# Earlier decay broadcasts and rescheduled scan, mask and bias work across the PE, DVE and Pool streams of the pipelined step

A Trainium2 kernel in raw Bass, reviewed for correctness before it was run.

## The reference

~~~python
import numpy as np
import jax
import jax.numpy as jnp
def _softmax(x, axis=-1):
    return jax.nn.softmax(x, axis=axis)
def _gelu(x):
    return jax.nn.gelu(x, approximate=True)
def _silu(x):
    return jax.nn.silu(x)
def _sigmoid(x):
    return jax.nn.sigmoid(x)
def _layernorm(x, axis=-1, eps=1e-05):
    m = jnp.mean(x, axis=axis, keepdims=True)
    v = jnp.var(x, axis=axis, keepdims=True)
    return (x - m) / jnp.sqrt(v + eps)
def _scatter_add(tgt, idx, src, axis=0):
    return tgt.at[idx].add(src)
def _segment_sum(src, seg, n):
    return jax.ops.segment_sum(src, seg, n)
kernel_name = 'mk_recurrent_d1_jaxref_r8_b4e00b'
def setup_inputs(seed: int=0):
    np.random.seed(seed)
    _w = jnp.asarray
    def _L0_attn_setup():
        import jax, jax.numpy as jnp
        import numpy as np
        D_MODEL = 128
        STATE = 64
        HEADS = 8
        EXPAND = 2
        INNER = EXPAND * D_MODEL
        HEAD_DIM = INNER // HEADS
        PROJ_OUT = 2 * INNER + 2 * STATE + HEADS
        BATCH, SEQ = (2, 128)
        EPS = 1e-05
        def _layer_norm(x, gamma, beta):
            mu = jnp.mean(x, axis=-1, keepdims=True)
            xc = x - mu
            var = jnp.mean(xc * xc, axis=-1, keepdims=True)
            return xc * jax.lax.rsqrt(var + EPS) * gamma + beta
        def _mamba2(u, W_in, b_in, A_log, D_skip, dt_bias, W_out, b_out):
            B, L, _ = u.shape
            zxbcdt = u @ W_in + b_in
            z = zxbcdt[..., :INNER]
            xs = zxbcdt[..., INNER:2 * INNER].reshape(B, L, HEADS, HEAD_DIM)
            Bm = zxbcdt[..., 2 * INNER:2 * INNER + STATE]
            Cm = zxbcdt[..., 2 * INNER + STATE:2 * INNER + 2 * STATE]
            dt = jax.nn.softplus(zxbcdt[..., 2 * INNER + 2 * STATE:] + dt_bias)
            A = -jnp.exp(A_log)
            decay = jnp.exp(dt * A)
            dtx = dt[..., None] * xs
            def step(h, inp):
                dec_t, dtx_t, B_t, C_t = inp
                h = dec_t[:, :, None, None] * h + dtx_t[..., None] * B_t[:, None, None, :]
                y = jnp.einsum('bhpn,bn->bhp', h, C_t)
                return (h, y)
            h0 = jnp.zeros((B, HEADS, HEAD_DIM, STATE), u.dtype)
            scan_in = (jnp.moveaxis(decay, 1, 0), jnp.moveaxis(dtx, 1, 0), jnp.moveaxis(Bm, 1, 0), jnp.moveaxis(Cm, 1, 0))
            _, ys = jax.lax.scan(step, h0, scan_in)
            y = jnp.moveaxis(ys, 0, 1)
            y = y + D_skip[None, None, :, None] * xs
            y = y.reshape(B, L, INNER) * jax.nn.silu(z)
            return y @ W_out + b_out
        key = jax.random.key(seed)
        ks = jax.random.split(key, 6)
        g = lambda k, shape, sc: jax.random.normal(k, shape, jnp.float32) * sc
        return {'input_tensor': jax.random.normal(ks[0], (BATCH, SEQ, D_MODEL), jnp.float32), 'ln_gamma': jnp.ones((D_MODEL,), jnp.float32), 'ln_beta': jnp.zeros((D_MODEL,), jnp.float32), 'W_in': g(ks[1], (D_MODEL, PROJ_OUT), 0.02), 'b_in': jnp.zeros((PROJ_OUT,), jnp.float32), 'A_log': jnp.log(jnp.arange(1, HEADS + 1, dtype=jnp.float32)), 'D_skip': jnp.ones((HEADS,), jnp.float32), 'dt_bias': g(ks[2], (HEADS,), 0.1), 'W_out': g(ks[3], (INNER, D_MODEL), 0.02), 'b_out': jnp.zeros((D_MODEL,), jnp.float32)}
    _L0_attn_in = _L0_attn_setup()
    def _L0_ffn_setup():
        import jax, jax.numpy as jnp
        import numpy as np
        DIM = 128
        def _reference_tuple_inner(x, W_r, W_k, W_v, mu_r, mu_k):
            B, T, C = x.shape
            x_prev = jnp.concatenate([jnp.zeros((B, 1, C), x.dtype), x[:, :-1, :]], axis=1)
            xr = mu_r * x + (1.0 - mu_r) * x_prev
            xk = mu_k * x + (1.0 - mu_k) * x_prev
            r = jax.nn.sigmoid(jnp.einsum('btc,dc->btd', xr, W_r))
            k = jnp.einsum('btc,dc->btd', xk, W_k)
            k_act = jnp.square(jax.nn.relu(k))
            out = r * jnp.einsum('btc,dc->btd', k_act, W_v)
            new_state = x[:, -1, :]
            return (out, new_state)
        key = jax.random.key(seed)
        ks = jax.random.split(key, 6)
        B, T, C = (8, 256, DIM)
        x = jax.random.normal(ks[0], (B, T, C), dtype=jnp.float32)
        s = 1.0 / np.sqrt(C)
        W_r = jax.random.uniform(ks[1], (C, C), jnp.float32, -s, s)
        W_k = jax.random.uniform(ks[2], (C, C), jnp.float32, -s, s)
        W_v = jax.random.uniform(ks[3], (C, C), jnp.float32, -s, s)
        mu_r = jax.random.uniform(ks[4], (C,), jnp.float32)
        mu_k = jax.random.uniform(ks[5], (C,), jnp.float32)
        return {'x': x, 'W_r': W_r, 'W_k': W_k, 'W_v': W_v, 'mu_r': mu_r, 'mu_k': mu_k}
    _L0_ffn_in = _L0_ffn_setup()
    _d = {'L0_attn_input_tensor': _L0_attn_in['input_tensor'], 'L0_attn_ln_gamma': _L0_attn_in['ln_gamma'], 'L0_attn_ln_beta': _L0_attn_in['ln_beta'], 'L0_attn_W_in': _L0_attn_in['W_in'], 'L0_attn_b_in': _L0_attn_in['b_in'], 'L0_attn_A_log': _L0_attn_in['A_log'], 'L0_attn_D_skip': _L0_attn_in['D_skip'], 'L0_attn_dt_bias': _L0_attn_in['dt_bias'], 'L0_attn_W_out': _L0_attn_in['W_out'], 'L0_attn_b_out': _L0_attn_in['b_out'], 'L0_ffn_W_r': _L0_ffn_in['W_r'], 'L0_ffn_W_k': _L0_ffn_in['W_k'], 'L0_ffn_W_v': _L0_ffn_in['W_v'], 'L0_ffn_mu_r': _L0_ffn_in['mu_r'], 'L0_ffn_mu_k': _L0_ffn_in['mu_k']}
    _x0 = _d['L0_attn_input_tensor']
    _d['L0_attn_input_tensor'] = jax.random.normal(jax.random.fold_in(jax.random.key(seed), 1), (32, 256, 128), dtype=_x0.dtype)
    del _x0
    return _d
def reference(L0_attn_input_tensor, L0_attn_ln_gamma, L0_attn_ln_beta, L0_attn_W_in, L0_attn_b_in, L0_attn_A_log, L0_attn_D_skip, L0_attn_dt_bias, L0_attn_W_out, L0_attn_b_out, L0_ffn_W_r, L0_ffn_W_k, L0_ffn_W_v, L0_ffn_mu_r, L0_ffn_mu_k):
    def _L0_attn_ref(input_tensor, ln_gamma, ln_beta, W_in, b_in, A_log, D_skip, dt_bias, W_out, b_out):
        import jax, jax.numpy as jnp
        import numpy as np
        D_MODEL = 128
        STATE = 64
        HEADS = 8
        EXPAND = 2
        INNER = EXPAND * D_MODEL
        HEAD_DIM = INNER // HEADS
        PROJ_OUT = 2 * INNER + 2 * STATE + HEADS
        BATCH, SEQ = (2, 128)
        EPS = 1e-05
        def _layer_norm(x, gamma, beta):
            mu = jnp.mean(x, axis=-1, keepdims=True)
            xc = x - mu
            var = jnp.mean(xc * xc, axis=-1, keepdims=True)
            return xc * jax.lax.rsqrt(var + EPS) * gamma + beta
        def _mamba2(u, W_in, b_in, A_log, D_skip, dt_bias, W_out, b_out):
            B, L, _ = u.shape
            zxbcdt = u @ W_in + b_in
            z = zxbcdt[..., :INNER]
            xs = zxbcdt[..., INNER:2 * INNER].reshape(B, L, HEADS, HEAD_DIM)
            Bm = zxbcdt[..., 2 * INNER:2 * INNER + STATE]
            Cm = zxbcdt[..., 2 * INNER + STATE:2 * INNER + 2 * STATE]
            dt = jax.nn.softplus(zxbcdt[..., 2 * INNER + 2 * STATE:] + dt_bias)
            A = -jnp.exp(A_log)
            decay = jnp.exp(dt * A)
            dtx = dt[..., None] * xs
            def step(h, inp):
                dec_t, dtx_t, B_t, C_t = inp
                h = dec_t[:, :, None, None] * h + dtx_t[..., None] * B_t[:, None, None, :]
                y = jnp.einsum('bhpn,bn->bhp', h, C_t)
                return (h, y)
            h0 = jnp.zeros((B, HEADS, HEAD_DIM, STATE), u.dtype)
            scan_in = (jnp.moveaxis(decay, 1, 0), jnp.moveaxis(dtx, 1, 0), jnp.moveaxis(Bm, 1, 0), jnp.moveaxis(Cm, 1, 0))
            _, ys = jax.lax.scan(step, h0, scan_in)
            y = jnp.moveaxis(ys, 0, 1)
            y = y + D_skip[None, None, :, None] * xs
            y = y.reshape(B, L, INNER) * jax.nn.silu(z)
            return y @ W_out + b_out
        normed = _layer_norm(input_tensor, ln_gamma, ln_beta)
        out = _mamba2(normed, W_in, b_in, A_log, D_skip, dt_bias, W_out, b_out)
        return input_tensor + out
    def _L0_ffn_ref(x, W_r, W_k, W_v, mu_r, mu_k):
        import jax, jax.numpy as jnp
        import numpy as np
        DIM = 128
        def _reference_tuple_inner(x, W_r, W_k, W_v, mu_r, mu_k):
            B, T, C = x.shape
            x_prev = jnp.concatenate([jnp.zeros((B, 1, C), x.dtype), x[:, :-1, :]], axis=1)
            xr = mu_r * x + (1.0 - mu_r) * x_prev
            xk = mu_k * x + (1.0 - mu_k) * x_prev
            r = jax.nn.sigmoid(jnp.einsum('btc,dc->btd', xr, W_r))
            k = jnp.einsum('btc,dc->btd', xk, W_k)
            k_act = jnp.square(jax.nn.relu(k))
            out = r * jnp.einsum('btc,dc->btd', k_act, W_v)
            new_state = x[:, -1, :]
            return (out, new_state)
        return _reference_tuple_inner(x, W_r, W_k, W_v, mu_r, mu_k)[0]
    x = L0_attn_input_tensor
    xn = _layernorm(x, axis=-1)
    s = _L0_attn_ref(xn, L0_attn_ln_gamma, L0_attn_ln_beta, L0_attn_W_in, L0_attn_b_in, L0_attn_A_log, L0_attn_D_skip, L0_attn_dt_bias, L0_attn_W_out, L0_attn_b_out)
    g = _silu(_L0_ffn_ref(xn, L0_ffn_W_r, L0_ffn_W_k, L0_ffn_W_v, L0_ffn_mu_r, L0_ffn_mu_k))
    x = x + s * g
    return x
_drawn_inputs = setup_inputs
def setup_inputs(seed=0):
    import zlib
    import numpy as np
    out = dict(_drawn_inputs(seed))
    spreads = {'L0_attn_ln_gamma': (1.0, 0.6),
     'L0_attn_ln_beta': (0.0, 0.8),
     'L0_attn_b_in': (0.0, 0.8),
     'L0_attn_D_skip': (1.0, 0.6),
     'L0_attn_b_out': (0.0, 0.8)}
    factors = {'L0_attn_W_in': 8.0,
     'L0_attn_A_log': 8.0,
     'L0_attn_dt_bias': 8.0,
     'L0_attn_W_out': 8.0,
     'L0_ffn_W_r': 6.275,
     'L0_ffn_mu_r': 8.0}
    for name, (base, spread) in spreads.items():
        noise = np.random.default_rng([zlib.crc32(name.encode()), seed]).standard_normal(out[name].shape)
        drawn = base * np.exp(spread * noise) if base else spread * noise
        out[name] = jnp.asarray(drawn.astype(out[name].dtype))
    for name, factor in factors.items():
        out[name] = (out[name] * factor).astype(out[name].dtype)
    return out
~~~

## The kernel before

This version passed the check below.

Parts that the change does not touch are left out, as marked.

~~~python
from contextlib import ExitStack
import numpy as np
import concourse.bass as bass
from concourse import mybir
P = 128
F32 = mybir.dt.float32
BF16 = mybir.dt.bfloat16
ALU = mybir.AluOpType
ACT = mybir.ActivationFunctionType
BATCH, SEQ, D = 32, 256, 128
HEADS, HEAD_DIM, STATE = 8, 32, 64
INNER = HEADS * HEAD_DIM
TILES = 4
SEQS = TILES * P // SEQ
GROUPS = BATCH * SEQ // (TILES * P)
TOK = TILES * P
XD = INNER + HEADS
EPS = 1e-5
LOG1P_DEG = 9
SLOTS = 4
POOL_HEADS = (1, 3, 5)
DVE_HEADS = tuple(h for h in range(HEADS) if h not in POOL_HEADS)
HALVES = INNER // P
C_GAMMA, C_BETA, C_MUR, C_MUK, C_BZ, C_BBC, C_BXS, C_DSK, C_RESET = 0, 1, 2, 3, 4, 6, 7, 9, 11
NCOL = 12
R_BXD, R_DTB, R_ALOG, R_BOUT, R_DROW = 0, XD, XD + HEADS, XD + 2 * HEADS, XD + 2 * HEADS + D
NROW = XD + 3 * HEADS + D
W_Z, W_XD, W_BC, W_K, W_R, W_V, W_O = 0, INNER, INNER + XD, INNER + XD + P, INNER + XD + 2 * P, INNER + XD + 3 * P, INNER + XD + 4 * P
NW = W_O + HALVES * D
# ... lines 30 to 33 left out
def build(nc, x, weights, cols, rows, f32_consts, bf16_consts, out):
# ... lines 35 to 37 left out
    with ExitStack() as ctx:
        def sb(name, shape, dt=F32):
            return ctx.enter_context(nc.sbuf_tensor(name, shape, dt))
        def sem(name):
            return ctx.enter_context(nc.semaphore(name))
# ... lines 43 to 45 left out
        colc = sb("colc", [P, NCOL])
        rowc = sb("rowc", [P, NROW])
        fc = sb("fc", [P, TOK + P])
        eye4 = fc[:, 0:TOK]
# ... lines 50 to 70 left out
        xc = sb("xc", [P, TILES, D])
        xn = sb("xn", [P, TILES, D])
        uh = sb("uh", [P, TILES, D])
        xn_bias = pair("xn_bias", [P, TILES, D])
        xn_t = sb("xn_t", [P, SEQS, SEQ + 1])
        u_t = pair("u_t", [P, TOK])
# ... lines 77 to 114 left out
        front = [ctx.enter_context(nc.psum_tensor(f"front{i}", [P, 512], F32)) for i in range(3)]
        bcast = [ctx.enter_context(nc.psum_tensor(f"bcast{i}", [P, 512], F32)) for i in range(2)]
        y_ps = [ctx.enter_context(nc.psum_tensor(f"y_ps{i}", [P, 512], F32)) for i in range(2)]
        misc = ctx.enter_context(nc.psum_tensor("misc", [P, 512], F32))
# ... lines 119 to 125 left out
        xc_ready = sem("xc_ready")
        xn_ready = sem("xn_ready")
        xn_bias_ready = sem("xn_bias_ready")
        xnt_ps, ut_ps = sem("xnt_ps"), sem("ut_ps")
        xnt_ready, ut_ready = sem("xnt_ready"), sem("ut_ready")
# ... lines 131 to 167 left out
        out_ps = sem("out_ps")
        s_ready, s_gate_ready, final_ready = sem("s_ready"), sem("s_gate_ready"), sem("final_ready")
        def after(eng, semaphore, value):
            if not isinstance(value, int) or value > 0:
# ... lines 172 to 182 left out
        def _(sp):
            sp.dma_start(x_all[:, 0:TILES, :], x_tiles[:, 0:TILES, :]).then_inc(x_in[0], 16)
            sp.dma_start(colc[:, :], cols).then_inc(consts_in, 16)
            sp.dma_start(wraw[:, :], weights).then_inc(consts_in, 16)
            sp.dma_start(rowc[:, :], rows).then_inc(consts_in, 16)
            sp.dma_start(fc[:, :], f32_consts).then_inc(consts_in, 16)
            sp.dma_start(bc[:, :], bf16_consts).then_inc(consts_in, 16)
# ... lines 190 to 201 left out
        def _(pe):
# ... lines 203 to 208 left out
            mm(misc[:, P:P + XD], xc[:, 0, :], wraw[:, W_XD:W_XD + XD], start=True, stop=True).then_inc(setup_pe, 1)
            pe.wait_ge(setup_dve, 2)
            pe.wait_ge(setup_act, 1)
            def spread(b, p, h):
                after(pe, scan_done, b * 8 + (h - 1))
                mm(bcast[h % 2][:, :], sel_head[:, h, :], decay_rows[p][0:24, 0:TOK],
                   start=True, stop=True).then_inc(bcast_ps, 1)
            def apply_mask(b, p, h):
                if h in POOL_HEADS:
                    pe.wait_ge(mask_pool, b * len(POOL_HEADS) + (POOL_HEADS.index(h) + 1))
                else:
                    pe.wait_ge(mask_dve, b * len(DVE_HEADS) + (DVE_HEADS.index(h) + 1))
                q = 32 * (h % 4)
                for t in range(TILES):
                    last = mm(y_ps[h // 4][q:q + 32, t * P:(t + 1) * P], dtx[p][:, t, h * HEAD_DIM:(h + 1) * HEAD_DIM],
                              masks[:, h % SLOTS, t * P:(t + 1) * P], start=False, stop=True, skip_group_check=True)
                last.then_inc(y_done, 1)
            def step(s, p, full=False):
                f, b, o = (True, True, True) if full else (s < GROUPS, 1 <= s <= GROUPS, s >= 2)
                g, gb, go, pb = s, s - 1, s - 2, 1 - p
                if f:
                    pe.wait_ge(xn_ready, g * 8 + 8)
                    after(pe, r_tanh_ready, g)
                    for t in range(TILES):
                        last = nc.tensor.transpose(front[1][:, t * P:(t + 1) * P], uh[:, t, :], eye)
                    last.then_inc(ut_ps, 1)
                    after(pe, decays_ready, g * 2)
                    for t in range(TILES):
                        last = nc.tensor.transpose(front[0][:, t * P:(t + 1) * P], xn[:, t, :], eye)
                    last.then_inc(xnt_ps, 1)
                if b:
                    pe.wait_ge(rows_ready, gb + 1)
                    spread(gb, pb, 0)
                    spread(gb, pb, 1)
                if f:
                    pe.wait_ge(ut_ready, g + 1)
                    for t in range(TILES):
                        if t == 0:
                            after(pe, rows_ready, g)
                        elif t == 1:
                            pe.wait_ge(xnt_ready, g + 1)
                        elif t == 3:
                            pe.wait_ge(xs_taken, g * 4 + 1)
                        mm(front[(2 + t) % 3][:, 0:XD], u_t[p][:, t * P:(t + 1) * P], w_in[:, W_XD:W_XD + XD],
                           start=True, stop=True).then_inc(xs_ps, 1)
                if b:
                    after(pe, yz_ready, gb * 4)
                    for c in range(HALVES):
                        last = mm(y_ps[c][:, :], w_skip[:, c * P:(c + 1) * P], u_t[pb][:, :], start=True, stop=True,
                                  skip_group_check=True)
                    last.then_inc(skip_done, 1)
                    pe.wait_ge(dtx_ready, gb + 1)
                    apply_mask(gb, pb, 0)
                    spread(gb, pb, 2)
                if f:
                    for c in range(HALVES):
                        pe.wait_ge(xs_taken, g * 4 + 2 + c)
                        mm(front[c][:, :], w_in[:, W_Z + c * P:W_Z + (c + 1) * P], u_t[p][:, :],
                           start=True, stop=True).then_inc(z_ps, 1)
                if b:
                    apply_mask(gb, pb, 1)
                    spread(gb, pb, 3)
                if f:
                    pe.wait_ge(xs_taken, g * 4 + 4)
                    mm(front[2][:, :], w_in[:, W_BC:W_BC + P], u_t[p][:, :], start=True, stop=True).then_inc(bc_ps, 1)
                if o:
                    pe.wait_ge(yz_ready, go * 4 + 4)
                    pe.wait_ge(rkv_ready, s if full else min(s, GROUPS))
                    for t in range(TILES):
                        for c in range(HALVES):
                            last = mm(misc[:, t * P:(t + 1) * P], yz[:, c, t * P:(t + 1) * P], w_out[:, c * D:(c + 1) * D],
                                      start=(c == 0), stop=(c == HALVES - 1))
                    last.then_inc(out_ps, 1)
                if f:
                    pe.wait_ge(z_taken, g * 4 + 2)
                    pe.wait_ge(xk_ready, g + 1)
                    mm(front[0][:, :], wraw[:, W_K:W_K + P], xk_t[:, :, :], start=True, stop=True).then_inc(k_ps, 1)
                if b:
                    apply_mask(gb, pb, 2)
                    spread(gb, pb, 4)
                if f:
                    pe.wait_ge(z_taken, g * 4 + 4)
                    pe.wait_ge(bc_ready, g * 2 + 2)
                    for q in range(SEQS):
                        a = q * SEQ
                        mm(front[1 + q][:, 0:SEQ], b_t[:, a:a + P], c_t[:, a:a + SEQ], start=True, stop=True)
                        mm(front[1 + q][:, SEQ:SEQ + P], b_t[:, a + P:a + SEQ], c_t[:, a + P:a + SEQ],
                           start=True, stop=True).then_inc(g_ps, 1)
                if b:
                    if o:
                        pe.wait_ge(s_ready, go + 1)
                    for c in range(HALVES):
                        last = mm(misc[:, c * 2 * P:(c + 1) * 2 * P], sel_half[:, c, :], decay_rows[pb][0:24, TOK:TOK + SEQS * P],
                                  start=True, stop=True)
                    last.then_inc(p_ps, 1)
                    apply_mask(gb, pb, 3)
                    spread(gb, pb, 5)
                if f:
                    pe.wait_ge(k_relu_ready, g + 1)
                    pe.wait_ge(dt_parts_ready, g + 1)
                    for n, (mask, t0) in enumerate(((upto_b, 1), (after_b, 0))):
                        for part in range(3):
                            last = mm(front[0][:, n * 16:n * 16 + 16], mask, dt_a_parts[:, part, t0:TILES:2, :],
                                      start=(part == 0), stop=(part == 2))
                    last.then_inc(sums_ps, 1)
                if b:
                    pe.wait_ge(p_ready, gb + 1)
                    pe.wait_ge(dtx_r_ready, gb + 1)
                    pe.wait_ge(g_off_ready, gb * 2 + 2)
                    for c in range(HALVES):
                        for q in range(SEQS):
                            last = mm(misc[:, (c * SEQS + q) * P:(c * SEQS + q + 1) * P], dtx_r[pb][:, q, c * P:(c + 1) * P],
                                      g_off[pb][:, q, :], start=True, stop=True)
                    last.then_inc(off_ps, 1)
                if f:
                    pe.wait_ge(xr_ready, g + 1)
                    pe.wait_ge(g_diag_ready, g * 2 + 1)
                    pe.wait_ge(g_off_ready, g * 2 + 1)
                    for t in range(TILES):
                        last = mm(front[1][:, t * P:(t + 1) * P], xr_t[:, t // 2, (t % 2) * P:(t % 2 + 1) * P],
                                  wraw[:, W_R:W_R + P], start=True, stop=True)
                    last.then_inc(r_ps, 1)
                if b:
                    apply_mask(gb, pb, 4)
                    spread(gb, pb, 6)
                if f:
                    pe.wait_ge(g_diag_ready, g * 2 + 2)
                    pe.wait_ge(g_off_ready, g * 2 + 2)
                    pe.wait_ge(parts_ready, g + 1)
                    for t in range(TILES + SEQS):
                        last = nc.tensor.transpose(rows_ps[:, t * P:(t + 1) * P], decay_parts[:, t, :], eye_b)
                    last.then_inc(rows_done, 1)
                if b:
                    apply_mask(gb, pb, 5)
                    spread(gb, pb, 7)
                if f:
                    if b:
                        pe.wait_ge(off_ready, gb + 1)
                    pe.wait_ge(k_act_ready, g + 1)
                    for t in range(TILES):
                        last = mm(misc[:, t * P:(t + 1) * P], k_act[:, t * P:(t + 1) * P], wraw[:, W_V:W_V + P],
                                  start=True, stop=True)
                    last.then_inc(v_ps, 1)
                if b:
                    apply_mask(gb, pb, 6)
                    apply_mask(gb, pb, 7)
            steps(pe, step)
        @block.scalar
        def _(act):
            fn = nc.scalar.activation
            act.wait_ge(consts_in, 80)
            fn(neg_a[:, :], rowc[:, R_ALOG:R_ALOG + HEADS], ACT.Exp).then_inc(setup_act, 1)
            act.wait_ge(setup_dve, 2)
            def normalise(g):
                act.wait_ge(xc_ready, g * 2 + 2)
                after(act, xnt_ps, g)
                after(act, ut_ps, g)
                after(act, xn_bias_ready, g)
                for kind, dst in ((1, uh), (0, xn)):
                    for t in range(TILES):
                        fn(dst[:, t, :], xc[:, t, :], ACT.Copy, scale=rstd[:, kind, t:t + 1]).then_inc(xn_ready, 1)
            normalise(0)
            def step(s, p, full=False):
                n, f, b = (True,) * 3 if full else (s + 1 < GROUPS, s < GROUPS, 1 <= s <= GROUPS)
                g, gb = s, s - 1
                if f:
                    pe_xn = front[0][:, :].rearrange("p (q t) -> p q t", q=SEQS)
                    act.wait_ge(ut_ps, g + 1)
                    after(act, skip_done, g - 1)
                    fn(u_t[p][:, :], front[1][:, :], ACT.Copy).then_inc(ut_ready, 1)
                    act.wait_ge(xnt_ps, g + 1)
                    after(act, xk_ready, g)
                    fn(xn_t[:, :, 1:SEQ + 1], pe_xn, ACT.Copy).then_inc(xnt_ready, 1)
                    act.wait_ge(xs_taken, g * 4 + 4)
                    after(act, dt_ready, g)
                    fn(dt_abs[:, :, :], xs_dt[:, :, INNER:XD], ACT.Abs).then_inc(dt_abs_ready, 1)
                    act.wait_ge(dt_abs_ready, g + 1)
                    fn(dt_exp[:, :, :], dt_abs[:, :, :], ACT.Exp, scale=-1.0).then_inc(dt_exp_ready, 1)
# ... lines 387 to 419 left out
                    act.wait_ge(rows_done, g + 1)
                    after(act, bcast_ps, (g - 1) * 8)
                    after(act, p_ps, g - 1)
                    fn(decay_rows[p][:, :], rows_ps, ACT.Copy).then_inc(rows_ready, 1)
                if n:
                    normalise(g + 1)
                if f:
                    act.wait_ge(rkv_ready, g + 1)
                    after(act, gate4_ready, g)
                    fn(rkv_tanh[:, :], rkv[:, :], ACT.Tanh, scale=0.25).then_inc(rkv_tanh_ready, 1)
            steps(act, step)
        @block.gpsimd
        def _(pool):
            tt = nc.gpsimd.tensor_tensor
            nc.gpsimd.memset(xn_t[:, :, 0:1], 0.0)
            nc.gpsimd.memset(zeros[:, :, :], 0.0)
            nc.gpsimd.memset(decay_parts[:, :, 24:32], 0.0)
            nc.gpsimd.memset(minus_half[:, :, :], -0.5).then_inc(setup_pool, 1)
            pool.wait_ge(setup_pool, 1)
            pool.wait_ge(consts_in, 80)
            def per_tile(column):
                return column.unsqueeze(2).to_broadcast([P, TILES, D])
            def normalise(g):
                pool.wait_ge(var_ready, g * 2 + 2)
                at = bass.ds(g * TILES, TILES)
                after(pool, xn_ready, g * 8)
                tt(rstd[:, :, :], variances[:, :, :], minus_half[:, :, :], ALU.pow).then_inc(xc_ready, 1)
                tt(xc[:, :, :], x_all[:, at, :], per_tile(mean[:, :]), ALU.subtract).then_inc(xc_ready, 1)
            def mask_head(b, p, h):
                pool.wait_ge(scan_done, b * 8 + h + 1)
                tt(masks[:, h % SLOTS, :], masks[:, h % SLOTS, :], g_diag[p][:, :, :].rearrange("p t i -> p (t i)"),
                   ALU.mult).then_inc(mask_pool, 1)
            pool.wait_ge(setup_dve, 2)
            normalise(0)
            def step(s, p, full=False):
                n, f, b, o = (True,) * 4 if full else (s + 1 < GROUPS, s < GROUPS, 1 <= s <= GROUPS, s >= 2)
                g, gb, go, pb = s, s - 1, s - 2, 1 - p
                if f:
                    pool.wait_ge(xnt_ready, g + 1)
                    after(pool, xk_ready, g)
                    tt(diff[:, :, :], xn_t[:, :, 1:SEQ + 1], xn_t[:, :, 0:SEQ], ALU.subtract).then_inc(diff_ready, 1)
                if b:
                    mask_head(gb, pb, 1)
                if f:
                    pool.wait_ge(xn_ready, g * 8 + 8)
                    after(pool, s_ready, g - 1)
                    tt(xn_bias[p][:, :, :], xn[:, :, :], rowc[:, R_BOUT:R_BOUT + D].unsqueeze(1).to_broadcast([P, TILES, D]),
                       ALU.add).then_inc(xn_bias_ready, 1)
                if b:
                    mask_head(gb, pb, 3)
                if n:
                    normalise(g + 1)
                if f:
                    pool.wait_ge(decays_ready, g * 2 + 2)
                    after(pool, rows_done, g)
                    wide, part = decays[:, 0:TILES + SEQS, :], decay_parts
                    tt(part[:, :, 0:8], wide, zeros[:, :, :], ALU.add).then_inc(split_chain, 1)
                    pool.wait_ge(split_chain, g * 3 + 1)
                    tt(decays_rest[:, :, :], wide, part[:, :, 0:8], ALU.subtract).then_inc(split_chain, 1)
                    pool.wait_ge(split_chain, g * 3 + 2)
                    tt(part[:, :, 8:16], decays_rest[:, :, :], zeros[:, :, :], ALU.add).then_inc(split_chain, 1)
                    pool.wait_ge(split_chain, g * 3 + 3)
                    tt(part[:, :, 16:24], decays_rest[:, :, :], part[:, :, 8:16], ALU.subtract).then_inc(parts_ready, 1)
                if b:
                    mask_head(gb, pb, 5)
                if f:
                    pool.wait_ge(dt_ready, g + 1)
                    after(pool, y_done, (g - 1) * 8)
                    for t in range(TILES):
                        last = tt(dtx[p][:, t, :].rearrange("p (h e) -> p h e", h=HEADS),
                                  xs_dt[:, t, 0:INNER].rearrange("p (h e) -> p h e", h=HEADS),
                                  dt[:, t, :].unsqueeze(2).to_broadcast([P, HEADS, HEAD_DIM]), ALU.mult)
                    last.then_inc(dtx_ready, 1)
                if o:
                    pool.wait_ge(s_ready, go + 1)
                    pool.wait_ge(gate4_ready, go + 1)
                    after(pool, final_ready, go)
                    tt(s_gate[:, :], s_out[:, :], gate4[p][:, :], ALU.mult).then_inc(s_gate_ready, 1)
                if f:
                    pool.wait_ge(dtx_ready, g + 1)
                    after(pool, off_ps, g - 1)
                    for q in range(SEQS):
                        last = tt(dtx_r[p][:, q, :].rearrange("p (h e) -> p h e", h=HEADS),
                                  dtx[p][:, 2 * q, :].rearrange("p (h e) -> p h e", h=HEADS),
                                  decays[:, TILES + SEQS + q, :].unsqueeze(2).to_broadcast([P, HEADS, HEAD_DIM]), ALU.mult)
                    last.then_inc(dtx_r_ready, 1)
            steps(pool, step)
        @block.vector
        def _(dve):
            v = nc.vector
            dve.wait_ge(consts_in, 80)
            v.tensor_copy(xc[:, 0, :], colc[:, C_BETA:C_BETA + 1].to_broadcast([P, P])).then_inc(setup_dve, 1)
            v.tensor_scalar(w_in[:, :], wraw[:, 0:W_K], colc[:, C_GAMMA:C_GAMMA + 1], None, ALU.mult).then_inc(dt_chain, 1)
            v.tensor_scalar(w_out[:, :], wraw[:, W_O:W_O + HALVES * D], 0.5, None, ALU.mult)
            dve.wait_ge(dt_chain, 1)
            v.tensor_tensor(w_skip[:, :].rearrange("p (h e) -> p h e", h=HEADS),
                            w_in[:, W_XD:W_XD + INNER].rearrange("p (h e) -> p h e", h=HEADS),
                            rowc[:, R_DROW:R_DROW + HEADS].unsqueeze(2).to_broadcast([P, HEADS, HEAD_DIM]), ALU.mult)
            dve.wait_ge(setup_pe, 1)
            v.tensor_tensor(bias_col[:, :], misc[:, 0:5], colc[:, C_BZ:C_BZ + 5], ALU.add).then_inc(dt_chain, 1)
            v.tensor_tensor(bias_xd[:, :], misc[:, P:P + XD], rowc[:, R_BXD:R_BXD + XD], ALU.add).then_inc(dt_chain, 1)
            dve.wait_ge(dt_chain, 3)
            v.tensor_scalar(half_bias[:, :], bias_col[:, 0:2], 0.5, None, ALU.mult)
            v.tensor_tensor(bias_col[:, 3:5], bias_col[:, 3:5], colc[:, C_DSK:C_DSK + 2], ALU.mult)
            v.tensor_tensor(bias_xd[:, INNER:XD], bias_xd[:, INNER:XD], rowc[:, R_DTB:R_DTB + HEADS], ALU.add)
            dve.wait_ge(setup_act, 1)
            v.tensor_scalar(neg_a[:, :], neg_a[:, :], -1.0, None, ALU.mult).then_inc(setup_dve, 1)
            dve.wait_ge(setup_dve, 2)
            SETUP = 3
# ... lines 529 to 534 left out
            def norm_gaps(g):
                dve.wait_ge(norm_chain, g * 9 + 4)
                v.tensor_tensor(m_gap[:, :], m_even, m_odd, ALU.subtract).then_inc(norm_chain, 1)
                v.tensor_tensor(q_sum[:, :], q_even, q_odd, ALU.add).then_inc(norm_chain, 1)
            def norm_mean(g):
                dve.wait_ge(norm_chain, g * 9 + 6)
                after(dve, xc_ready, g * 2)
                v.scalar_tensor_tensor(out=mean[:, :], in0=m_gap[:, :], scalar=-0.5, in1=m_even,
                                       op0=ALU.mult, op1=ALU.add).then_inc(norm_chain, 1)
                v.tensor_tensor(m_gap2[:, :], m_gap[:, :], m_gap[:, :], ALU.mult).then_inc(norm_chain, 1)
            def norm_deviations(g):
                dve.wait_ge(norm_chain, g * 9 + 8)
                v.scalar_tensor_tensor(out=q_all[:, :], in0=m_gap2[:, :], scalar=D / 4.0, in1=q_sum[:, :],
                                       op0=ALU.mult, op1=ALU.add).then_inc(norm_chain, 1)
            def norm_variances(g):
                dve.wait_ge(norm_chain, g * 9 + 9)
                v.tensor_scalar(variances[:, 0, :], q_all[:, :], 1.0 / D, EPS, ALU.mult, ALU.add).then_inc(var_ready, 1)
                v.tensor_scalar(variances[:, 1, :], q_all[:, :], (1.0 + EPS) / D, EPS * EPS, ALU.mult, ALU.add).then_inc(var_ready, 1)
            def scan(b, h):
                dve.wait_ge(bcast_ps, b * 8 + h + 1)
                after(dve, y_done, b * 8 + (h + 1 - SLOTS))
                v.tensor_tensor_scan(masks[:, h % SLOTS, :], bcast[h % 2][:, :], eye4, 0.0, ALU.mult, ALU.add).then_inc(scan_done, 1)
            def mask_head(b, p, h):
                dve.wait_ge(scan_done, b * 8 + h + 1)
                v.tensor_tensor(masks[:, h % SLOTS, :], masks[:, h % SLOTS, :],
                                g_diag[p][:, :, :].rearrange("p t i -> p (t i)"), ALU.mult).then_inc(mask_dve, 1)
            def take_xs(g, t):
                dve.wait_ge(xs_ps, g * 4 + t + 1)
                if t == 0:
                    after(dve, dtx_ready, g)
                v.tensor_tensor(xs_dt[:, t, :], front[(2 + t) % 3][:, 0:XD], bias_xd[:, :], ALU.add).then_inc(xs_taken, 1)
            def log1p(g, k):
                done = LOG1P_DEG - k
# ... lines 568 to 571 left out
                else:
                    dve.wait_ge(dt_chain, g * 13 + (SETUP + done))
                    v.scalar_tensor_tensor(out=q, in0=poly[:, (k + 1) % 2, :, :], scalar=coef[k], in1=e,
                                           op0=ALU.add, op1=ALU.mult).then_inc(dt_chain, 1)
            def dt_value(g):
                dve.wait_ge(dt_chain, g * 13 + (SETUP + 10))
                v.scalar_tensor_tensor(out=dt[:, :, :], in0=xs_dt[:, :, INNER:XD], scalar=0.0, in1=poly[:, 0, :, :],
                                       op0=ALU.max, op1=ALU.add).then_inc(dt_ready, 1)
            def dt_decay(g):
                dve.wait_ge(dt_ready, g + 1)
                after(dve, decays_ready, g * 2)
                v.tensor_tensor(dt_a[:, :, :], dt[:, :, :], neg_a[:, :].unsqueeze(1).to_broadcast([P, TILES, HEADS]),
                                ALU.mult).then_inc(dt_a_ready, 1)
            def dt_part(g, n):
# ... lines 586 to 598 left out
            def take_g(g, p, q):
                dve.wait_ge(g_ps, g * 2 + q + 1)
                if q == 0:
                    after(dve, mask_pool, (g - 1) * len(POOL_HEADS))
                diagonal = front[1 + q][:, :].rearrange("p (t i) -> p t i", i=SEQ)[:, :, 0:P]
                v.tensor_tensor(g_diag[p][:, 2 * q:2 * q + 2, :], diagonal, causal.unsqueeze(1).to_broadcast([P, 2, P]),
                                ALU.mult).then_inc(g_diag_ready, 1)
            def silu_z(g, p, c):
                dve.wait_ge(z_taken, g * 4 + 2 * c + 2)
                v.scalar_tensor_tensor(out=z_silu2[p][:, c, :], in0=z_tanh[:, c, :], scalar=1.0, in1=z_t[:, c, :],
                                       op0=ALU.add, op1=ALU.mult).then_inc(z_done, 1)
            def mix(g, mu, dst, done, used):
                dve.wait_ge(diff_ready, g + 1)
                after(dve, used, g)
                v.scalar_tensor_tensor(out=dst[:, :, :], in0=diff[:, :, :], scalar=colc[:, mu:mu + 1], in1=xn_t[:, :, 0:SEQ],
                                       op0=ALU.mult, op1=ALU.add).then_inc(done, 1)
            def read_y(b, p):
                dve.wait_ge(y_done, b * 8 + 8)
                after(dve, out_ps, b)
                for c in range(HALVES):
                    y = y_ps[c][:, :].rearrange("p (q a i) -> p q a i", q=SEQS, a=2)
                    z = z_silu2[p][:, c, :].rearrange("p (q a i) -> p q a i", q=SEQS, a=2)
                    dst = yz[:, c, :].rearrange("p (q a i) -> p q a i", q=SEQS, a=2)
                    v.scalar_tensor_tensor(out=y_sum[:, c, :, :], in0=y[:, :, 1, :], scalar=bias_col[:, 3 + c:4 + c],
                                           in1=y_off[:, c, :, :], op0=ALU.add, op1=ALU.add).then_inc(y_chain, 1)
                    v.scalar_tensor_tensor(out=dst[:, :, 0, :], in0=y[:, :, 0, :], scalar=bias_col[:, 3 + c:4 + c],
                                           in1=z[:, :, 0, :], op0=ALU.add, op1=ALU.mult).then_inc(yz_ready, 1)
                    dve.wait_ge(y_chain, b * 2 + c + 1)
                    v.tensor_tensor(dst[:, :, 1, :], y_sum[:, c, :, :], z[:, :, 1, :], ALU.mult).then_inc(yz_ready, 1)
            for t in range(TILES):
                norm_stats(0, 0, t)
            norm_gaps(0)
            norm_mean(0)
            norm_deviations(0)
            norm_variances(0)
            def step(s, p, full=False):
                n, f, b, o = (True,) * 4 if full else (s + 1 < GROUPS, s < GROUPS, 1 <= s <= GROUPS, s >= 2)
                g, gb, go, pb = s, s - 1, s - 2, 1 - p
                if b:
                    scan(gb, 0)
                    mask_head(gb, pb, 0)
                    scan(gb, 1)
                if f:
                    for t in range(TILES):
                        take_xs(g, t)
                    mix(g, C_MUK, xk_t, xk_ready, k_ps)
                if b:
                    scan(gb, 2)
                if f:
                    log1p(g, 9)
                if n:
                    norm_stats(g + 1, 1 - p, 0)
                if f:
                    log1p(g, 8)
                if n:
                    norm_stats(g + 1, 1 - p, 1)
                if f:
                    log1p(g, 7)
                if n:
                    norm_stats(g + 1, 1 - p, 2)
                if f:
                    log1p(g, 6)
                if n:
                    norm_stats(g + 1, 1 - p, 3)
                if f:
                    log1p(g, 5)
                if b:
                    mask_head(gb, pb, 2)
                if f:
                    log1p(g, 4)
                if n:
                    norm_gaps(g + 1)
                if f:
                    log1p(g, 3)
                if n:
                    norm_mean(g + 1)
                if f:
                    log1p(g, 2)
                if n:
                    norm_deviations(g + 1)
                if f:
                    log1p(g, 1)
                if n:
                    norm_variances(g + 1)
                if f:
                    log1p(g, 0)
                if b:
                    scan(gb, 3)
                if f:
                    dt_value(g)
                    mix(g, C_MUR, xr_t, xr_ready, r_ps)
                    dt_decay(g)
                if o:
                    dve.wait_ge(out_ps, go + 1)
                    dve.wait_ge(xn_bias_ready, go + 1)
                    after(dve, s_gate_ready, go)
                    v.tensor_tensor(s_out[:, :], misc[:, :], xn_bias[p][:, :, :].rearrange("p t d -> p (t d)"),
                                    ALU.add).then_inc(s_ready, 1)
                if f:
                    dt_part(g, 0)
                    silu_z(g, p, 0)
                    dt_part(g, 1)
                if b:
                    scan(gb, 4)
                if f:
                    dt_part(g, 2)
                    take_g(g, p, 0)
                    dt_part(g, 3)
                    take_g(g, p, 1)
                if b:
                    mask_head(gb, pb, 4)
                    scan(gb, 5)
                if f:
                    silu_z(g, p, 1)
                if b:
                    dve.wait_ge(off_ps, gb + 1)
                    dve.wait_ge(p_ready, gb + 1)
                    v.tensor_tensor(y_off[:, :, :, :].rearrange("p c q i -> p (c q i)"), misc[:, :],
                                    p_bc[:, :, :, :].rearrange("p c q i -> p (c q i)"), ALU.mult).then_inc(off_ready, 1)
                    scan(gb, 6)
                    mask_head(gb, pb, 6)
                    scan(gb, 7)
                    mask_head(gb, pb, 7)
                if f:
                    dve.wait_ge(v_ps, g + 1)
                    dve.wait_ge(r_tanh_ready, g + 1)
                    after(dve, rkv_tanh_ready, g)
                    after(dve, gate4_ready, g)
                    v.scalar_tensor_tensor(out=rkv[:, :], in0=r_tanh[:, :], scalar=1.0, in1=misc[:, :],
                                           op0=ALU.add, op1=ALU.mult).then_inc(rkv_ready, 1)
                if o:
                    dve.wait_ge(s_gate_ready, go + 1)
                    at = bass.ds(go * TILES, TILES)
                    x_o = x_all[:, at, :]
                    v.scalar_tensor_tensor(out=x_o, in0=s_gate[:, :].rearrange("p (t d) -> p t d", d=D), scalar=0.25, in1=x_o,
                                           op0=ALU.mult, op1=ALU.add).then_inc(final_ready, 1)
                if b:
                    dve.wait_ge(off_ready, gb + 1)
                    read_y(gb, pb)
                if f:
                    dve.wait_ge(rkv_tanh_ready, g + 1)
                    after(dve, s_gate_ready, g - 1)
                    v.scalar_tensor_tensor(out=gate4[p][:, :], in0=rkv_tanh[:, :], scalar=1.0, in1=rkv[:, :],
                                           op0=ALU.add, op1=ALU.mult).then_inc(gate4_ready, 1)
            steps(dve, step)
def constants():
    k, m = np.indices((P, P))
    f32 = np.concatenate([np.tile(np.eye(P), (1, TILES)), k <= m], axis=1).astype(np.float32)
    row = np.arange(P)[:, None]
    real = row < 24
    head_of = np.where(real, row % HEADS, -1)
    sel_head = np.concatenate([np.repeat(head_of == h, P, axis=1) for h in range(HEADS)], axis=1)
    sel_half = head_of == (np.arange(INNER) // HEAD_DIM)[None, :]
    b16 = np.concatenate([k == m, k <= m, k > m, sel_head, sel_half], axis=1)
    return f32, b16.astype(mybir.dt.np(BF16))
def kernel(L0_attn_input_tensor, L0_attn_ln_gamma, L0_attn_ln_beta, L0_attn_W_in, L0_attn_b_in, L0_attn_A_log, L0_attn_D_skip,
           L0_attn_dt_bias, L0_attn_W_out, L0_attn_b_out, L0_ffn_W_r, L0_ffn_W_k, L0_ffn_W_v, L0_ffn_mu_r, L0_ffn_mu_k):
    import concourse.bacc as bacc
    from concourse.bass_utils import run_bass_kernel_spmd
    x = np.ascontiguousarray(np.asarray(L0_attn_input_tensor)).reshape(BATCH * SEQ, D)
    w_in, b_in = np.asarray(L0_attn_W_in), np.asarray(L0_attn_b_in)
    z, xs, bc_, dt = slice(0, INNER), slice(INNER, 2 * INNER), slice(2 * INNER, 2 * INNER + 2 * STATE), slice(2 * INNER + 2 * STATE, None)
    w_out = np.asarray(L0_attn_W_out)
    weights = np.concatenate([w_in[:, z], w_in[:, xs], w_in[:, dt], w_in[:, bc_], np.asarray(L0_ffn_W_k).T, np.asarray(L0_ffn_W_r).T,
                              np.asarray(L0_ffn_W_v).T] + [w_out[c * P:(c + 1) * P] for c in range(HALVES)], axis=1)
# ... lines 764 to 770 left out
    rows = np.tile(row[None, :], (P, 1))
# ... lines 772 to 775 left out
    args = [nc.dram_tensor(n, list(a.shape), mybir.dt.from_np(a.dtype), kind="ExternalInput").ap() for n, a in arrays.items()]
    out = nc.dram_tensor("out", [BATCH * SEQ, D], F32, kind="ExternalOutput").ap()
# ... lines 778 to 781 left out
~~~

## The change

The change issues the decay broadcasts of heads 2 to 7 earlier in the PE stream, so that a DVE scan finds its input ready instead of waiting behind an `apply_mask`. The DVE scans and head masks move forward to match, with scan 2 between the `take_xs` calls and `y_off` after scan 7. On Pool, the `xn_bias` sum moves behind the decay split so that mask 3 and the next normalise start sooner. All semaphore formulas stay as they were, since the order of heads within each stream is kept.

~~~diff
--- before.py
+++ after.py
@@ -248,30 +248,35 @@
                         elif t == 1:
                             pe.wait_ge(xnt_ready, g + 1)
                         elif t == 3:
                             pe.wait_ge(xs_taken, g * 4 + 1)
+                        if b and t == 2:
+                            spread(gb, pb, 2)
                         mm(front[(2 + t) % 3][:, 0:XD], u_t[p][:, t * P:(t + 1) * P], w_in[:, W_XD:W_XD + XD],
                            start=True, stop=True).then_inc(xs_ps, 1)
                 if b:
                     after(pe, yz_ready, gb * 4)
                     for c in range(HALVES):
                         last = mm(y_ps[c][:, :], w_skip[:, c * P:(c + 1) * P], u_t[pb][:, :], start=True, stop=True,
                                   skip_group_check=True)
                     last.then_inc(skip_done, 1)
+                    spread(gb, pb, 3)
                     pe.wait_ge(dtx_ready, gb + 1)
                     apply_mask(gb, pb, 0)
-                    spread(gb, pb, 2)
                 if f:
                     for c in range(HALVES):
                         pe.wait_ge(xs_taken, g * 4 + 2 + c)
                         mm(front[c][:, :], w_in[:, W_Z + c * P:W_Z + (c + 1) * P], u_t[p][:, :],
                            start=True, stop=True).then_inc(z_ps, 1)
                 if b:
+                    spread(gb, pb, 4)
                     apply_mask(gb, pb, 1)
-                    spread(gb, pb, 3)
                 if f:
                     pe.wait_ge(xs_taken, g * 4 + 4)
                     mm(front[2][:, :], w_in[:, W_BC:W_BC + P], u_t[p][:, :], start=True, stop=True).then_inc(bc_ps, 1)
+                if b:
+                    apply_mask(gb, pb, 2)
+                    spread(gb, pb, 5)
                 if o:
                     pe.wait_ge(yz_ready, go * 4 + 4)
                     pe.wait_ge(rkv_ready, s if full else min(s, GROUPS))
                     for t in range(TILES):
@@ -282,11 +287,8 @@
                 if f:
                     pe.wait_ge(z_taken, g * 4 + 2)
                     pe.wait_ge(xk_ready, g + 1)
                     mm(front[0][:, :], wraw[:, W_K:W_K + P], xk_t[:, :, :], start=True, stop=True).then_inc(k_ps, 1)
-                if b:
-                    apply_mask(gb, pb, 2)
-                    spread(gb, pb, 4)
                 if f:
                     pe.wait_ge(z_taken, g * 4 + 4)
                     pe.wait_ge(bc_ready, g * 2 + 2)
                     for q in range(SEQS):
@@ -300,10 +302,10 @@
                     for c in range(HALVES):
                         last = mm(misc[:, c * 2 * P:(c + 1) * 2 * P], sel_half[:, c, :], decay_rows[pb][0:24, TOK:TOK + SEQS * P],
                                   start=True, stop=True)
                     last.then_inc(p_ps, 1)
+                    spread(gb, pb, 6)
                     apply_mask(gb, pb, 3)
-                    spread(gb, pb, 5)
                 if f:
                     pe.wait_ge(k_relu_ready, g + 1)
                     pe.wait_ge(dt_parts_ready, g + 1)
                     for n, (mask, t0) in enumerate(((upto_b, 1), (after_b, 0))):
@@ -328,10 +330,10 @@
                         last = mm(front[1][:, t * P:(t + 1) * P], xr_t[:, t // 2, (t % 2) * P:(t % 2 + 1) * P],
                                   wraw[:, W_R:W_R + P], start=True, stop=True)
                     last.then_inc(r_ps, 1)
                 if b:
+                    spread(gb, pb, 7)
                     apply_mask(gb, pb, 4)
-                    spread(gb, pb, 6)
                 if f:
                     pe.wait_ge(g_diag_ready, g * 2 + 2)
                     pe.wait_ge(g_off_ready, g * 2 + 2)
                     pe.wait_ge(parts_ready, g + 1)
@@ -339,9 +341,8 @@
                         last = nc.tensor.transpose(rows_ps[:, t * P:(t + 1) * P], decay_parts[:, t, :], eye_b)
                     last.then_inc(rows_done, 1)
                 if b:
                     apply_mask(gb, pb, 5)
-                    spread(gb, pb, 7)
                 if f:
                     if b:
                         pe.wait_ge(off_ready, gb + 1)
                     pe.wait_ge(k_act_ready, g + 1)
@@ -459,13 +460,8 @@
                     after(pool, xk_ready, g)
                     tt(diff[:, :, :], xn_t[:, :, 1:SEQ + 1], xn_t[:, :, 0:SEQ], ALU.subtract).then_inc(diff_ready, 1)
                 if b:
                     mask_head(gb, pb, 1)
-                if f:
-                    pool.wait_ge(xn_ready, g * 8 + 8)
-                    after(pool, s_ready, g - 1)
-                    tt(xn_bias[p][:, :, :], xn[:, :, :], rowc[:, R_BOUT:R_BOUT + D].unsqueeze(1).to_broadcast([P, TILES, D]),
-                       ALU.add).then_inc(xn_bias_ready, 1)
                 if b:
                     mask_head(gb, pb, 3)
                 if n:
                     normalise(g + 1)
@@ -479,8 +475,13 @@
                     pool.wait_ge(split_chain, g * 3 + 2)
                     tt(part[:, :, 8:16], decays_rest[:, :, :], zeros[:, :, :], ALU.add).then_inc(split_chain, 1)
                     pool.wait_ge(split_chain, g * 3 + 3)
                     tt(part[:, :, 16:24], decays_rest[:, :, :], part[:, :, 8:16], ALU.subtract).then_inc(parts_ready, 1)
+                if f:
+                    pool.wait_ge(xn_ready, g * 8 + 8)
+                    after(pool, s_ready, g - 1)
+                    tt(xn_bias[p][:, :, :], xn[:, :, :], rowc[:, R_BOUT:R_BOUT + D].unsqueeze(1).to_broadcast([P, TILES, D]),
+                       ALU.add).then_inc(xn_bias_ready, 1)
                 if b:
                     mask_head(gb, pb, 5)
                 if f:
                     pool.wait_ge(dt_ready, g + 1)
@@ -638,13 +639,18 @@
                     scan(gb, 0)
                     mask_head(gb, pb, 0)
                     scan(gb, 1)
                 if f:
-                    for t in range(TILES):
-                        take_xs(g, t)
+                    take_xs(g, 0)
+                    take_xs(g, 1)
+                if b:
+                    scan(gb, 2)
+                if f:
+                    take_xs(g, 2)
+                    take_xs(g, 3)
                     mix(g, C_MUK, xk_t, xk_ready, k_ps)
                 if b:
-                    scan(gb, 2)
+                    scan(gb, 3)
                 if f:
                     log1p(g, 9)
                 if n:
                     norm_stats(g + 1, 1 - p, 0)
@@ -682,9 +688,9 @@
                     norm_variances(g + 1)
                 if f:
                     log1p(g, 0)
                 if b:
-                    scan(gb, 3)
+                    scan(gb, 4)
                 if f:
                     dt_value(g)
                     mix(g, C_MUR, xr_t, xr_ready, r_ps)
                     dt_decay(g)
@@ -698,27 +704,26 @@
                     dt_part(g, 0)
                     silu_z(g, p, 0)
                     dt_part(g, 1)
                 if b:
-                    scan(gb, 4)
+                    mask_head(gb, pb, 4)
                 if f:
                     dt_part(g, 2)
                     take_g(g, p, 0)
                     dt_part(g, 3)
                     take_g(g, p, 1)
                 if b:
-                    mask_head(gb, pb, 4)
                     scan(gb, 5)
                 if f:
                     silu_z(g, p, 1)
                 if b:
+                    scan(gb, 6)
+                    mask_head(gb, pb, 6)
+                    scan(gb, 7)
                     dve.wait_ge(off_ps, gb + 1)
                     dve.wait_ge(p_ready, gb + 1)
                     v.tensor_tensor(y_off[:, :, :, :].rearrange("p c q i -> p (c q i)"), misc[:, :],
                                     p_bc[:, :, :, :].rearrange("p c q i -> p (c q i)"), ALU.mult).then_inc(off_ready, 1)
-                    scan(gb, 6)
-                    mask_head(gb, pb, 6)
-                    scan(gb, 7)
                     mask_head(gb, pb, 7)
                 if f:
                     dve.wait_ge(v_ps, g + 1)
                     dve.wait_ge(r_tanh_ready, g + 1)
~~~

## The check

The check is the build for the chip, then a run in the instruction-level simulator with its race detector on. The run must end, and the outputs must be finite and agree with the reference within bounds. The ways it can end:

A. it passes
B. a data race: two accesses to the same memory (SBUF, PSUM or DRAM) that nothing orders, a PSUM bank conflict among them
C. a semaphore race: a wait that different increments can meet, or an increment or clear that is not ordered with a wait and can change what the wait sees
D. deadlock or hang: instructions wait on each other for ever, whether the build finds the cycle, the simulator stops, or the run times out
E. NaN or inf turns up in an output or on the way
F. wrong values: finite, but they differ from the reference by more than the check allows
G. a read of memory that was never written or still holds another tile's data, or an access out of bounds
H. the build refuses the kernel: no space, an operand or instruction that the hardware rules do not allow, or a check of the builder such as low-precision accumulation
I. the chip stops the program with an error

## The review, before the run

**Step kinds.** `GROUPS` is 32*256/512 = 16. From `f, b, o = ... (s < GROUPS, 1 <= s <= GROUPS, s >= 2)`, steps run 0 to 17. Step 0 has `f` only, step 1 has `f` and `b`, and steps 2 to 15 have all three. Step 16 has `b` and `o` without `f`, and step 17 has `o` only. Every moved line must hold for each kind.

**`bcast_ps` counts (least trusted).** `scan(b, h)` waits for `bcast_ps >= b*8+h+1`, so each group needs exactly eight spreads.
- Steps 1 to 15 issue spreads 0, 1, 2 (inside the xs loop), 3, 4, 5, 6, 7. That is eight, in order.
- At step 16 the new line `if b and t == 2: spread(gb, pb, 2)` sits inside `if f:` / `for t in range(TILES)`. With `f` false the loop is not emitted, so spread 2 is not emitted either.
- The old spread 2 stood in an `if b:` block after `apply_mask(gb, pb, 0)`. That line is removed and nothing replaces it in the drain step.
- On DVE, `scan(gb, 2)` is under its own `if b:`, so all eight scans are still emitted.

**Trace of step 16, gb = 15, base 120.**
- Spreads 0 and 1 bring `bcast_ps` to 121 and 122. Scans 0 and 1 run.
- Spread 3 waits for `scan_done` 122 and brings the count to 123. Scan 2 accepts 123 but reads `bcast[0]`, which still holds head 0's decays.
- Spread 4 (124) releases scan 3, spread 5 (125) scan 4, spread 6 (126) scan 5, and spread 7 (127) scan 6.
- Scan 7 waits for 128, and no spread is left. DVE stops there, before `y_off` and mask 7.
- PE finishes `apply_mask` 6 and then waits in `apply_mask` 7 for `mask_dve` 80, which never comes. `read_y` for group 15 and its output never happen.

**Would something else fail first?** In the shifted sequence each scan is released one spread late. A spread into `bcast[h % 2]` still waits for `scan_done >= b*8+(h-1)`, so the scan of head h-2 has finished reading. No unordered access to `bcast` arises. `bcast_ps` is incremented only by PE and in order, so no semaphore race arises. Scan 2's wrong head gives finite data, and the run never reaches the comparison.

**Other moves, checked for steps with `f`:**
- `bcast` reuse: spread 2 waits for scan 0, spread 3 for scan 1, and so on up to spread 7 for scan 5. Each of those scans precedes its dependants on DVE. Safe.
- `masks` slots: `after(dve, y_done, b * 8 + (h + 1 - SLOTS))` still covers head h-4. Scan 4 needs apply 0, scan 6 needs apply 2, and scan 7 needs apply 3, all earlier on PE. Safe.
- `mask_dve` order is 0, 2, 4, 6, 7 and `mask_pool` order is 1, 3, 5, matching `apply_mask`. Safe.
- `y_ps`: the skip matmul with `start=True` still precedes every accumulating apply, and no other start touches those banks. Safe.
- `misc`: out, `s_ready`, p, `p_ready`, off, `off_ready`, v, `rkv_ready`. The later `y_off` only delays v. Scan 7 needs spread 7, which PE issues before it waits for `off_ready`, so there is no cycle.
- Apply 2 now precedes the out matmul. Mask 2 comes before the DVE wait on `out_ps`, so there is no cycle.
- `xn`: the later `xn_bias` is still protected by `after(act, xn_bias_ready, g)` in the ACT normalise. `xn_bias[p]` reuse still waits for `s_ready` g-1. Safe.
- `g_diag`: mask 4 reads `g_diag[pb]` while `take_g` writes `g_diag[p]`. Safe.
- `decay_rows`: ACT waits for `bcast_ps` (g-1)*8, which the groups before the last do reach.
- Shapes, dtypes and numerics do not change.

Chances: A 2%, B 1%, C 1%, D 93%, E 0.5%, F 1.5%, G 0.5%, H 0.3%, I 0.2%.

Forecast: D

## The result

The version deadlocked.

~~~text
DeadlockException: Deadlock detected!
simulate(): machine quiescent with 21 timeline(s) still parked — deadlock:
  core 0 I-1121: parked on DeviceAcquire { device: Engine { engine: PE, component: WAIT_STAGE }, role: OTHER, parts: DeviceParts { mask: 65535, mode: 0 } }
  core 0 I-1121: parked on SemWait { wait: SyncWait { sync_type: semaphore, id: 156, ant_name: Some("mask_dve"), wait_mode: sem_ge_imm, wait_value: Some(80), wait_reg: None }, receive_overhead_ns: 29 }
  core 0 I-1122: parked on DeviceAcquire { device: Engine { engine: PE, component: WAIT_STAGE }, role: OTHER, parts: DeviceParts { mask: 65535, mode: 0 } }
  core 0 I-1123: parked on DeviceAcquire { device: Engine { engine: PE, component: WAIT_STAGE }, role: OTHER, parts: DeviceParts { mask: 65535, mode: 0 } }
  core 0 I-1124: parked on DeviceAcquire { device: Engine { engine: PE, component: WAIT_STAGE }, role: OTHER, parts: DeviceParts { mask: 65535, mode: 0 } }
  core 0 I-1126: parked on DeviceAcquire { device: Engine { engine: PE, component: WAIT_STAGE }, role: OTHER, parts: DeviceParts { mask: 65535, mode: 0 } }
  core 0 I-1865: parked on SemWait { wait: SyncWait { sync_type: semaphore, id: 166, ant_name: Some("s_ready"), wait_mode: sem_ge_imm, wait_value: Some(16), wait_reg: None }, receive_overhead_ns: 8 }
  core 0 I-2933: parked on SemWait { wait: SyncWait { sync_type: semaphore, id: 154, ant_name: Some("bcast_ps"), wait_mode: sem_ge_imm, wait_value: Some(128), wait_reg: None }, receive_overhead_ns: 11 }
  core 0 I-2965: parked on SemWait { wait: SyncWait { sync_type: semaphore, id: 97, ant_name: Some("barrier_Pool_Activation_PE_DVE_SP_release"), wait_mode: sem_ge_imm, wait_value: Some(1), wait_reg: None }, receive_overhead_ns: 4 }
  core 0 I-2979: parked on SemWait { wait: SyncWait { sync_type: semaphore, id: 168, ant_name: Some("final_ready"), wait_mode: sem_ge_reg, wait_value: None, wait_reg: Some("SP_tmp_105") }, receive_overhead_ns: 0 }
  The program has branches, so an instruction said to be still to come may never run.
  Core 0: DVE is stuck at I-2933 (EventSemaphore, just before kernel.py:557): bcast_ps (Sem154) is 127 and must be >= 128. Everything found on this core that adds to it has run; PE I-1104 (Matmult, kernel.py:214) is the last in program order.
  Core 0: PE is stuck at I-1121 (Matmult, kernel.py:223): mask_dve (Sem156) is 79 and must be >= 80. DVE I-2939 (TensorTensor, kernel.py:560) would add 1, but comes 4 instructions after I-2933, where DVE is stuck.
[cut]
~~~

## The repair

A later version passed the same check. Against the failing version:

~~~diff
--- before.py
+++ after.py
@@ -207,18 +207,21 @@
                 mm(misc[:, n:n + 1], wraw[:, at:at + P], beta, start=True, stop=True)
             pe.wait_ge(setup_dve, 1)
             mm(misc[:, P:P + XD], xc[:, 0, :], wraw[:, W_XD:W_XD + XD], start=True, stop=True).then_inc(setup_pe, 1)
             pe.wait_ge(setup_dve, 2)
             pe.wait_ge(setup_act, 1)
             def spread(b, p, h):
                 after(pe, scan_done, b * 8 + (h - 1))
                 mm(bcast[h % 2][:, :], sel_head[:, h, :], decay_rows[p][0:24, 0:TOK],
                    start=True, stop=True).then_inc(bcast_ps, 1)
+            def project_xs(p, t):
+                mm(front[(2 + t) % 3][:, 0:XD], u_t[p][:, t * P:(t + 1) * P], w_in[:, W_XD:W_XD + XD],
+                   start=True, stop=True).then_inc(xs_ps, 1)
             def apply_mask(b, p, h):
                 if h in POOL_HEADS:
                     pe.wait_ge(mask_pool, b * len(POOL_HEADS) + (POOL_HEADS.index(h) + 1))
                 else:
                     pe.wait_ge(mask_dve, b * len(DVE_HEADS) + (DVE_HEADS.index(h) + 1))
                 q = 32 * (h % 4)
                 for t in range(TILES):
                     last = mm(y_ps[h // 4][q:q + 32, t * P:(t + 1) * P], dtx[p][:, t, h * HEAD_DIM:(h + 1) * HEAD_DIM],
                               masks[:, h % SLOTS, t * P:(t + 1) * P], start=False, stop=True, skip_group_check=True)
@@ -236,29 +239,28 @@
                     for t in range(TILES):
                         last = nc.tensor.transpose(front[0][:, t * P:(t + 1) * P], xn[:, t, :], eye)
                     last.then_inc(xnt_ps, 1)
                 if b:
                     pe.wait_ge(rows_ready, gb + 1)
                     spread(gb, pb, 0)
                     spread(gb, pb, 1)
                 if f:
                     pe.wait_ge(ut_ready, g + 1)
-                    for t in range(TILES):
-                        if t == 0:
-                            after(pe, rows_ready, g)
-                        elif t == 1:
-                            pe.wait_ge(xnt_ready, g + 1)
-                        elif t == 3:
-                            pe.wait_ge(xs_taken, g * 4 + 1)
-                        if b and t == 2:
-                            spread(gb, pb, 2)
-                        mm(front[(2 + t) % 3][:, 0:XD], u_t[p][:, t * P:(t + 1) * P], w_in[:, W_XD:W_XD + XD],
-                           start=True, stop=True).then_inc(xs_ps, 1)
+                    after(pe, rows_ready, g)
+                    project_xs(p, 0)
+                    pe.wait_ge(xnt_ready, g + 1)
+                    project_xs(p, 1)
+                if b:
+                    spread(gb, pb, 2)
+                if f:
+                    project_xs(p, 2)
+                    pe.wait_ge(xs_taken, g * 4 + 1)
+                    project_xs(p, 3)
                 if b:
                     after(pe, yz_ready, gb * 4)
                     for c in range(HALVES):
                         last = mm(y_ps[c][:, :], w_skip[:, c * P:(c + 1) * P], u_t[pb][:, :], start=True, stop=True,
                                   skip_group_check=True)
                     last.then_inc(skip_done, 1)
                     spread(gb, pb, 3)
                     pe.wait_ge(dtx_ready, gb + 1)
                     apply_mask(gb, pb, 0)
~~~

## Which parts matter

Each of these was run through the same check:

- only the part of the repair at lines 216 to 216 (from `def apply_mask(b, p, h):`) of the failing version: deadlocked, as before

## Why

The fault is the place of the moved broadcast in the PE stream. The change deletes `spread(gb, pb, 2)` from an `if b:` block. It puts the call back as `if b and t == 2:` inside the `for t in range(TILES)` loop, which stands under `if f:`. The broadcast therefore now needs both `f` and `b`. On DVE, `scan(gb, 2)` is still under `if b:` alone.

The two conditions differ in one step. `GROUPS` is 32*256/(4*128) = 16, and PE sets `f` from `s < GROUPS` and `b` from `1 <= s <= GROUPS`. At s = 16, `f` is false, `b` is true and `gb` is 15. All eight scans are issued there, but only seven spreads: 0, 1, 3, 4, 5, 6 and 7.

Groups 0 to 14 each add eight to `bcast_ps`, which makes 120. Group 15 adds seven, which makes 127. `scan(b, h)` waits for `b * 8 + h + 1`. The only head and group that give 128 are h = 7 and b = 15, which is the wait in the message: "bcast_ps (Sem154) is 127 and must be >= 128". The message adds that everything that increments it has run, the last being a PE matmul at line 214, the one in `spread`.

Code order gives the rest:
- In the DVE stream, scan 7 comes first, then `y_off`, then `mask_head(gb, pb, 7)`. DVE stops at scan 7.
- In the PE stream, spread 7 comes before `apply_mask(gb, pb, 6)` and `apply_mask(gb, pb, 7)`. PE has passed its last spread and stops at apply 7.
- For b = 15 and the fifth entry of `DVE_HEADS`, apply 7 waits for 15*5 + 5 = 80 on `mask_dve`, and the message has 79.

So PE waits for a mask behind DVE's stopping point, while DVE waits for an increment that no instruction will make. It is a missing producer rather than a reordering cycle. The wait for `s_ready` 16 fits Pool's wait in step 17 (`go` = 15), and the wait for `final_ready` uses an SP register. Both depend on later DVE work.

The count also hides a data fault. Spread 3 brings `bcast_ps` to 123, so scan 2 is released and reads `bcast[0]`, which still holds head 0's decays. From scan 3 to scan 6 each `bcast` buffer already holds the right head, and for scan 7 too only the count is short. No run shows the wrong values, because the program never ended.

The repair unrolls the loop. `project_xs(p, 0)` and `project_xs(p, 1)` stay under `if f:`, `spread(gb, pb, 2)` gets its own `if b:`, and `project_xs` 2 and 3 follow under `if f:` again. With `f` and `b` both true the PE order is unchanged, including the waits on `rows_ready`, `xnt_ready` and `xs_taken`. At s = 16 the broadcast is issued again, with both its matmul and its increment.

This cures the fault: scan 2 again gets head 2's decays as well as the right count. Lowering the wait or adding a bare increment would free DVE but leave scan 2 on the wrong head (not run).

The part run with only the helper `project_xs` deadlocked as before. The definition does nothing until it is called, and serves only to write the split loop. The whole repair passed. The second part was not run alone, and as written it calls the helper. Keeping the loop and adding, right after it, a spread 2 for steps with `b` but without `f` should work equally well (not run).

## On a chip

Yes, by the code: the increment is absent from the instruction stream, so DVE would wait for `bcast_ps` 128 for ever and the run would not end. The Trainium skill's page "Debugging Trainium Hangs" lists unsatisfiable semaphore waits among the causes of kernel hangs; no run on a chip is shown.

## The review in hindsight

The review named the fault and the letter. The deciding step was "Every moved line must hold for each kind", after listing the five kinds of step. Applied to `if b and t == 2: spread(gb, pb, 2)`, it gave step 16 as the one with `b` but no `f`. Counting from base 120 then gave 127 against 128, and 80 on `mask_dve` for apply 7. Those are the numbers in the message.

The review also took the drain step spread by spread. That showed scan 2 released on head 0's decays, and why that could not surface first: each spread still waits for the scan two heads back, and DVE stops before the comparison. No real flaw appears; the safe items do not conflict with the run.

## What to carry to other kernels

When a call moves in a software-pipelined kernel, compare the conditions around its old and new places, then evaluate both for every kind of step, fill and drain included. A producer nested under a stricter condition than its consumer goes missing in the steps where the two conditions differ, and a cumulative count stays short in the steps after them. Count increments per group against the largest wait in that step. A cumulative semaphore that is one short can also release earlier waits on the wrong producer, so the repair must restore the work and not only the count.
